# A change to a kernel

A Trainium2 kernel in raw Bass. Each change is traced through the code before it is run; then its result is given, and at the end why.

## The inputs

The reference program's inputs, by name, type and shape:

~~~text
x: float32 [16, 256, 256]
ctx_1024: float32 [16, 256, 256]
mask_BxS2_bk0: bool [16, 256]
L0_attn_ln1_w: float32 [256]
L0_attn_ln1_b: float32 [256]
L0_attn_q_w: float32 [256, 256]
L0_attn_q_b: float32 [256]
L0_attn_k_w: float32 [256, 256]
L0_attn_k_b: float32 [256]
L0_attn_v_w: float32 [256, 256]
L0_attn_v_b: float32 [256]
L0_attn_o_w: float32 [256, 256]
L0_attn_o_b: float32 [256]
L0_attn_ln2_w: float32 [256]
L0_attn_ln2_b: float32 [256]
L0_attn_fc_w: float32 [1024, 256]
L0_attn_fc_b: float32 [1024]
L0_attn_proj_w: float32 [256, 1024]
L0_attn_proj_b: float32 [256]
L0_xattn_Wq: float32 [256, 256]
L0_xattn_bq: float32 [256]
L0_xattn_Wk: float32 [256, 256]
L0_xattn_bk: float32 [256]
L0_xattn_Wv: float32 [256, 256]
L0_xattn_bv: float32 [256]
L0_xattn_Wo: float32 [256, 256]
L0_xattn_bo: float32 [256]
L0_ffn_ew: float32 [6, 3]
L0_ffn_act_w: float32 [6]
L0_ffn_We: float32 [20, 256, 256]
L0_ffn_be: float32 [20, 256]
L0_ffn_Wq: float32 [6, 256, 256]
L0_ffn_Wk: float32 [6, 256, 256]
L0_ffn_Wv: float32 [6, 256, 256]
L0_ffn_Wo: float32 [6, 256, 256]
L0_ffn_ln_g: float32 [256]
L0_ffn_ln_b: float32 [256]
L1_attn_Wq: float32 [256, 256]
L1_attn_Wv: float32 [256, 256]
L1_attn_q_norm_w: float32 [16, 16]
L1_attn_v_norm_w: float32 [16, 16]
L1_xattn_Wq: float32 [256, 256]
L1_xattn_bq: float32 [256]
L1_xattn_Wkv: float32 [512, 256]
L1_xattn_bkv: float32 [512]
L1_xattn_qn_w: float32 [16]
L1_xattn_qn_b: float32 [16]
L1_xattn_kn_w: float32 [16]
L1_xattn_kn_b: float32 [16]
L1_xattn_Wo: float32 [256, 256]
L1_xattn_bo: float32 [256]
L1_ffn_w_freq_real: float32 [256, 256]
L1_ffn_w_freq_imag: float32 [256, 256]
L1_ffn_bias: float32 [256]
~~~

## The kernel

This version passes the check below. Parts that the changes do not touch are left out, as marked.

~~~python
from contextlib import ExitStack
import numpy as np
import concourse.bass as bass
from concourse import mybir
F32 = mybir.dt.float32
BF16 = mybir.dt.bfloat16
U8 = mybir.dt.uint8
ALU = mybir.AluOpType
ACT = mybir.ActivationFunctionType
AX = mybir.AxisListType.X
P = 128
NB = 16
S = 256
D = 256
NS = 3
NC = D // P
NH = 16
DH = D // NH
FH = 8
NODES = 6
MAX_PREV = 5
WINDOW = 64
SPAN = P + WINDOW
MASKED = -1e30
EXP_SET = "natural_log_exp_and_others"
GELU_SET = "gelu_and_others"
def cell_plan():
    plan, first = [], 0
    for c in range(NODES):
        n = min(c + 1, MAX_PREV)
        plan.append(((first + n - 1, first, first + n // 2), (c - 1, c - n, c - n + n // 2)))
        first += n
    return plan
CELL = cell_plan()
W_LOADED = (["a_q", "a_k", "a_v", "a_o"] + [f"fc{j}" for j in range(4)] + [f"proj{j}" for j in range(4)]
# ... lines 36 to 38 left out
W_GROUPS = {"a": (0, 4), "f": (4, 12), "x": (12, 16), "c": (16, 28), "y": (28, 34)}
W_COMPUTED = [f"{n}{c}" for c in range(NODES) for n in ("cq", "ck", "cv")] + ["fourier"]
WSLOT = {n: i for i, n in enumerate(W_LOADED + W_COMPUTED)}
W_SETUP = ["wr", "wi", "cos", "sin", "nsin"] + [f"{n}{c}" for c in range(NODES)
                                                for n in ("eqT", "ekT", "evT", "wq", "wk", "wv")]
NODE_LOADS = ("eqT", "wq", "ekT", "wk", "evT", "wv")
COLS = (["ln1_w", "ln1_b", "ln2_w", "ln2_b"] + [f"fc_b{j}" for j in range(4)] + ["x_bq", "x_bk", "x_bv"]
        + [f"{n}{c}" for c in range(NODES) for n in ("bq", "bk", "bv")]
        + ["r_vw", "r_qw", "y_qw", "y_qb", "y_kw", "y_kb", "y_bv"])
CSLOT = {n: i for i, n in enumerate(COLS)}
ROWS = ["a_qb", "a_kb", "a_vb", "a_ob", "proj_b", "x_bo", "ln_g", "ln_b", "y_bq", "y_bk", "y_bo", "f_b", "n5_b"]
RSLOT = {n: i for i, n in enumerate(ROWS)}
SLOTS = 10
X, CT, XT = 0, 1, 2
RAW, AGAIN, Z = 6, 7, 7
A_QKV, ELU, MIX, BIG1, BIG2 = (3, 4, 5), (6, 7), 6, (7, 8), (9, 2)
X1, Z2, HIDDEN = 4, 5, 6
X_K, X_V, X_Q = (3, 5), (6, 7), 8
HOME = {-1: XT, 0: 1, 1: 5, 2: 7, 3: 5, 4: XT, 5: 9}
C_K, C_V, C_Q = 3, 6, 8
SQUARES, R_Q, R_QT, R_V, STATE, R_OUT = (4, 7), 8, (4, 7), (6, 3), 8, 9
Y_K, Y_K_SQ, Y_KT, MASKS = 5, 7, (4, 7), 8
Y_Q, Y_Q_SQ, Y_QT, Y_V = 9, 5, (1, 5), (6, 3)
CTX = 9
NMT = {"x": 4, "c": 4, "y": 8}
OUT = 7
PIECES = 16
PH = NC * NH // PIECES
PT0 = NS * SLOTS
SETUP0 = 2 * SLOTS
SSLOT = {f"{n}{c}": SETUP0 + 6 * (c % 3) + j for c in range(NODES) for j, n in enumerate(NODE_LOADS)}
SSLOT.update({n: SETUP0 + j for j, n in enumerate(W_SETUP[:5] + ["arT", "aiT"])})
BANKS, PAIRS, HALVES, LONG = 8, 4, 2, 3
SINGLE = range(4, BANKS)
def quad(n):
    if n < 4:
        return "x", None, n // 2, n % 2
    if n < 16:
        return "c", (n - 4) // 2, (n - 4) % 2, None
    return "y", None, (n - 16) // 2, n % 2
def setup_steps():
    steps = []
    def do(engine, op, a, us, *needs, takes=(), frees=()):
        steps.append((engine, op, a, us, needs, takes, frees))
        return engine, op, a
    def folded(op, a, us, engine, out_us, *needs, also=()):
        p = do("PE", op, a, us, *needs, takes=("misc",))
        return do(engine, op, a, out_us, p, *also, frees=((p, 0),))
    w, node, cb, last, scale = {}, {}, [], {}, []
    w["a"] = do("SP", "w", "a", 3.2)
    def fold(c):
        node[c] = do("SP", "node", c, 4.8, *last.get(c - 3, ()))
        for j, n in enumerate("qkv"):
            folded("fold", (n, c), 1.8, "ACT" if j % 2 else "DVE", 0.6, node[c])
        cb.append(folded("cb", c, 1.2, "DVE", 0.2, node[c]))
        last[c] = tuple(("PE", "fold", (n, c)) for n in "qkv") + (("PE", "cb", c),)
# ... lines 95 to 113 left out
def entry_steps():
    steps = []
    def do(engine, op, a, us, *needs, takes=(), frees=()):
        steps.append((engine, op, a, us, needs, takes, frees))
        return engine, op, a
    def through(op, a, us, engine, out_us, *needs, also=()):
        p = do("PE", op, a, us, *needs, takes=("misc",))
        return do(engine, op, a, out_us, p, *also, frees=((p, 0),))
    def layer_norm(n, ready, *also):
        st = do("DVE", "ln_st", n, 0.95, ready)
        r = do("ACT", "ln_r", n, 0.5, st)
        return do("DVE", "ln_n", n, 0.6 if n != 5 else 1.2, r, *also)
    load = do("SP", "load", 0, 2.6)
    kept = do("DVE", "kept", 0, 0.6, load)
# ... lines 128 to 155 left out
    clear = do("POOL", "clear", 0, 1.1, ("PE", "down", 0))
# ... lines 157 to 162 left out
    st_done, nm_done = {}, {}
    def heads(n, q, k, v):
        kind, c, f, par = quad(n)
        b = do("PE", "s", n, 0.95 if kind != "x" else 0.9, q, k, *((nm_done[n - 2],) if n >= 2 else ()),
               takes=("score", "score"))
        maxed = [do("DVE", "s", (n, p), 1.13 if kind != "x" else 0.87, b, frees=((b, p),)) for p in range(2)]
        maxed = [do("DVE", "split", n, 0.3, *maxed)]
        b = do("PE", "nm", n, 0.22, *maxed, *((st_done[n - 2],) if n >= 2 else ()), takes=("misc",))
        nm_done[n] = b
        nm = do("ACT", "nm", n, 0.3, b, frees=((b, 0),))
        s = st_done[n] = do("PE", "st", n, 1.15 if kind != "x" else 1.35, nm, *((st_done[n - 1],) if par == 1 else ()),
                            *(("PE", "fold", (k, c)) for k in "qkv" for c in (4, 5)), ("PE", "cb", 4), ("PE", "cb", 5),
                            takes=("score", "score", "half") + (("ctx",) if par != 1 else ()))
        e = [do("ACT", "exp", (n, p), 0.85 if kind != "x" else 0.67, s, frees=((s, p),)) for p in range(2)]
        pv = do("PE", "pv", n, 1.75 if kind != "x" else 1.4, *e, v, *((("PE", "pv", n - 1),) if par == 1 else ()),
                frees=((s, 2),))
        if par == 0:
            return pv
        opened = s if par is None else st_done[n - 1]
        r = do("ACT", "norm", n, 0.6, pv, kept)
        return do("DVE", "norm", n, 0.4, r, frees=((opened, 3),))
    done = [heads(n, x_q, x_k, x_v) for n in range(4)]
    x_o = through("x_o", 0, 1.75, "DVE", 0.66, done[1], done[3], also=(xb,))
    x = layer_norm(4, x_o)
    node = {-1: through("c_t", 0, 0.44, "ACT", 0.48, x)}
    xl = do("POOL", "x+ln_b", 0, 1.1, node[-1])
    ck, cv = {}, {}
    def keys(c):
        ck[c] = through("ck", c, 1.75, "ACT", 0.72, node[CELL[c][1][1]], ("ACT", "fold", ("k", c)),
                        ("DVE", "cb", c), *((st_done[2 * c + 3],) if c else ()))
    def values(c):
        cv[c] = through("cv", c, 1.75, "ACT", 0.5, node[CELL[c][1][2]], ("DVE", "fold", ("v", c)),
                        *((("PE", "pv", 2 * c + 3),) if c else ()))
    for c in range(NODES):
        cq = through("cq", c, 1.75, "ACT", 0.72, node[c - 1], ("DVE", "fold", ("q", c)), ("DVE", "cb", c))
        if c == 0:
# ... lines 199 to 216 left out
        co = do("PE", "co", c, 1.75, eq, *done)
        node[c] = do("ACT" if c < NODES - 1 else "DVE", "co", c, 0.72, co, *((("PE", "cv", 4),) if c == 3 else ()),
                     ("DVE", "nb" if c < NODES - 1 else "n5", 0), frees=((eq, 0),))
    clear = do("POOL", "clear2", 0, 1.1, ("PE", "pv", 15))
    x = layer_norm(5, node[5], xl)
    x = layer_norm(6, x)
    r_t = through("r_t", 0, 0.44, "ACT", 0.48, x)
    scaled = []
    sums = []
# ... lines 226 to 239 left out
        pv = do("PE", "rpv", f, 0.8, state, m0, m1, frees=((p0, 0),))
# ... lines 241 to 267 left out
    after, left, freed_by = [[] for _ in steps], [0] * len(steps), [[] for _ in steps]
    for n, (_, _, _, _, needs, _, frees) in enumerate(steps):
# ... lines 270 to 276 left out
    first, last = place["SP", "load", 0], place["DVE", "ln_n", 9]
    missing = {(i, n): left[n] for i in range(-1, NB) for n in range(len(steps))}
    cleared = place["PE", "four", 2]
    bank, half, long_held = [True] * BANKS, [True] * HALVES, [0]
    def pick(takes):
        bank_left, half_left, units = list(bank), list(half), []
        for kind in takes:
# ... lines 284 to 301 left out
    def mark(kind, u, is_free):
        if kind == "half":
            half[u] = is_free
        elif kind == "score":
            bank[2 * u] = bank[2 * u + 1] = is_free
        else:
            bank[u] = is_free
            long_held[0] += 0 if kind != "ctx" else -1 if is_free else 1
# ... lines 310 to 357 left out
PLAN = program_plan()
class Dry:
    def _self(self, *a, **k):
        return self
# ... lines 362 to 365 left out
    def __init__(self, sem, step=1):
        self.sem, self.step, self.n = sem, step, 0
def build(nc, x, ctx_in, mask, w_all, w_setup, cols, rows, ew, act_w, out):
    ctx = ExitStack()
    with ctx:
        def sb(name, shape, dt=F32):
            return ctx.enter_context(nc.sbuf_tensor(name, shape, dt))
        def signal(name, step=1):
            return Signal(ctx.enter_context(nc.semaphore(name)), step)
        W = sb("weights", [P, len(WSLOT), NC, D])
        work = sb("work", [P, NS * SLOTS + 8, NC * D])
# ... lines 377 to 386 left out
        em = sb("em", [P, 2])
        m16 = sb("m16", [P, 2])
        eps = sb("eps", [P, 3])
        ones = sb("ones", [P, P])
        ones_bf = sb("ones_bf", [P, P], BF16)
        one_of = sb("one_of", [P, 2, 32])
        ewb = sb("ewb", [P, 3 * NODES])
        ews = sb("ews", [P, NODES, 3])
        actb = sb("actb", [P, NODES])
        cb = sb("cb", [P, 3, NODES, NC])
# ... lines 397 to 406 left out
        pair = [ctx.enter_context(nc.psum_tensor(f"banks{u}", [P, 2, 512], F32)) for u in range(PAIRS)]
        unit = pair + [pair[b // 2][:, b % 2, :] for b in SINGLE]
        small = [dict(
            st=sb(f"st{s}", [P, NC, 6]), mv=sb(f"mv{s}", [P, NC, 2]), lnv=sb(f"lnv{s}", [P, NC]),
            rstd=sb(f"rstd{s}", [P, NC]), head=sb(f"head{s}", [P, 3, NC, NH]),
            nmx=sb(f"nmx{s}", [P, 2, NC, P]),
            kept=sb(f"kept{s}", [P, 3]), mrow8=sb(f"mrow8{s}", [P, S], U8),
        ) for s in range(NS)]
        setup_pe = signal("s_setup_product")
# ... lines 416 to 424 left out
        vec = [signal(f"s_vector{s}") for s in range(NS)]
# ... lines 426 to 433 left out
        counted, home, half_of, before = {}, {}, {}, {}
        def tell(sig, *key):
            sig.n += sig.step
            counted[key] = (sig.sem, sig.n)
            return sig.sem, sig.step
        def when(*key):
            return counted.get(key, (None, 1))
        def at(*key):
            return unit[home.get(key, 0)]
        def freed(*key):
            return evicted[home.get(key, 0)].sem, 1
        def wslot(name):
            return W[:, WSLOT[name], :, :]
        def wflat(name):
            return W[:, WSLOT[name], :, :].rearrange("p c n -> p (c n)")
        def sslot(name):
            return work[:, SSLOT[name], :].rearrange("p (c n) -> p c n", c=NC)
        def c_(name, c):
            return col[:, c, CSLOT[name]:CSLOT[name] + 1]
        def cpair(name):
            return col[:, :, CSLOT[name]]
        def r1(name):
            return row[:, RSLOT[name], :]
        def r_(name):
            return row[:, RSLOT[name], :].unsqueeze(1).broadcast_to([P, NC, D])
        def slot(s, i):
            return work[:, s * SLOTS + i, :].rearrange("p (c n) -> p c n", c=NC)
        def flat(s, i, n=1):
            return work[:, s * SLOTS + i:s * SLOTS + i + n, :].rearrange("p a n -> p (a n)")
        def by_head(s, i):
            return slot(s, i).rearrange("p c (h d) -> p (c h) d", d=DH)
        def parity(t, par):
            return t.rearrange("p c (j w d) -> p (c j) w d", w=2, d=DH)[:, :, par, :]
        def hstat(s, j):
            return small[s]["head"][:, j].rearrange("p c h -> p (c h)")
        def halves(t):
            return t[:, :].rearrange("p (c n) -> p c n", c=NC)
        def of_entry(dram, i):
            return dram[i].rearrange("(c p) n -> p c n", p=P)
        def pt(half, g, n=1):
            return work[:, PT0 + 4 * half + g:PT0 + 4 * half + g + n, :]
        def nmax(s, n, part=0):
            return small[s]["nmx"][:, n % 2].rearrange("p c (g r) -> p g c r", r=32)[:, :, :, part]
        def upper(t):
            return t.bitcast(BF16).rearrange("p (n h) -> p n h", h=2)[:, :, 1]
        def nmax_upper(s, n, part):
            return small[s]["nmx"].bitcast(BF16)[:, n % 2].rearrange("p c (g r h) -> p g c r h", r=32, h=2)[:, :, :, part, 1]
        def stored_nmax(s, n):
            return slot(s, NMT[quad(n)[0]])[:, n % 2, :]
        def queries(kind, kc):
            return slice(kc * WINDOW, kc * WINDOW + SPAN) if kind == "x" else slice(0, S)
        def operands(s, n):
            kind, c, f, par = quad(n)
            if kind == "x":
                return slot(s, X_Q), slot(s, X_K[par]), slot(s, X_V[par])
            if kind == "c":
                return slot(s, C_Q), slot(s, C_K), slot(s, C_V)
            return slot(s, Y_QT[par]), slot(s, Y_KT[par]), slot(s, Y_V[par])
        def ctx_out(s, n):
            kind, c, f, par = quad(n)
            return slot(s, CTX)[:, f, :]
        def mix_views(s, p):
            c, h = p // (PIECES // NC), (p % (PIECES // NC)) * PH
            q = slot(s, A_QKV[0])[:, c, :].rearrange("p (h d) -> p h d", d=DH)[:, h:h + PH, :]
            k = slot(s, A_QKV[1])[:, c, :].rearrange("p (h d) -> p h d", d=DH)
            v = slot(s, A_QKV[2])[:, c, :].rearrange("p (h d) -> p d h", d=DH)
            mix = slot(s, MIX)[:, c, :].rearrange("p (h g) -> p h g", g=NH)[:, h:h + PH, :]
            big1 = flat(s, BIG1[p % 2]).rearrange("p (h g d) -> p h g d", g=NH, d=DH)
            big2 = flat(s, BIG2[p % 2]).rearrange("p (h g d) -> p h g d", g=NH, d=DH)
            return q, k, v, mix, big1, big2
        LN = {1: (X, Z, 0), 2: (X1, Z2, 0), 3: (X, X, 0), 4: (X, X, 0), 5: (HOME[5], HOME[5], 1),
              6: (X, X, 0), 7: (X, X, 0), 8: (X, X, 0), 9: (X, OUT, 0)}
        LN_READY = {1: ("x",), 2: ("a_o",), 3: ("down",), 4: ("x_o",), 5: ("node", 5), 6: ("ln_n", 5),
                    7: ("r_o",), 8: ("y_o",), 9: ("f",)}
        FOURIER = (("arT", (("wr", "cos"), ("wi", "sin")), 1.0), ("aiT", (("wi", "cos"), ("wr", "nsin")), 1.0),
                   ("fourier", (("arT", "cos"), ("aiT", "nsin")), 1.0 / D))
        def tensor(e):
# ... lines 511 to 513 left out
            def once(*key):
                if key not in met:
                    met.add(key)
                    e.wait_ge(*when(*key))
            uses, holder, halves_used, picked = [0] * len(unit), [None] * BANKS, [None] * HALVES, []
            def take(kind, *key):
                u = picked.pop(0)
                for b in (2 * u, 2 * u + 1) if kind == "score" else (u,):
                    if holder[b] and (b % 2 == 0 or kind != "score" or holder[b] != holder[b - 1]):
                        e.wait_ge(evicted[holder[b][0]].sem, holder[b][1])
                uses[u] += 1
                for b in (2 * u, 2 * u + 1) if kind == "score" else (u,):
                    holder[b] = (u, uses[u])
                counted[key], home[key] = (evicted[u].sem, uses[u]), u
                return unit[u]
            def book(i, n):
                half = picked.pop(0)
                half_of[i, n], before[i, n] = half, halves_used[half]
                halves_used[half] = (i, n)
            def transposes(b, src):
                for f in range(NC):
                    for c in range(NC):
                        ins = e.transpose(b[:, f * 256 + c * P:f * 256 + c * P + P],
                                          src[:, c, f * P:f * P + P], ident[:, :])
                return ins
            def tokens(b, w, xin, start=True, stop=True, closed=True):
                for m in range(NC):
                    for k in range(NC):
                        ins = e.matmul(b[:, m * 256:m * 256 + 256], xin[:, k, m * P:m * P + P],
                                       wslot(w)[:, k, :], start=(k == 0 and (m == 0 or closed)) if start else False,
                                       stop=(k == NC - 1 and (m == NC - 1 or closed)) if stop else False)
                return ins
            def features(b, w, xin, start=True, stop=True, closed=True):
                for m in range(NC):
                    for k in range(NC):
                        ins = e.matmul(b[:, m * 256:m * 256 + 256], wslot(w)[:, k, m * P:m * P + P],
                                       xin[:, k, :], start=(k == 0 and (m == 0 or closed)) if start else False,
                                       stop=(k == NC - 1 and (m == NC - 1 or closed)) if stop else False)
                return ins
            def banded(b, count):
                for j in range(count):
                    e.matmul(b[j // 2][:, j % 2, :].rearrange("p (c n) -> p c n", c=NC)[:, :, 0:SPAN], ident_bf[:, :],
                             band[:, :, :], start=True, stop=False)
            def product(b, pairs):
                for m in range(NC):
                    k = 0
                    for left, right in pairs:
                        for kc in range(NC):
                            ins = e.matmul(b[:, m * 256:m * 256 + 256], sslot(left)[:, kc, m * P:m * P + P],
                                           sslot(right)[:, kc, :], start=(k == 0), stop=(k == NC * len(pairs) - 1))
                            k += 1
                return ins
            for i, op, a, units in PLAN["PE"]:
# ... lines 567 to 674 left out
                elif op == "s":
                    kind, c, f, par = quad(a)
                    q, k, v = operands(s, a)
                    if a == 0:
                        e.wait_ge(*when("x_q", i))
                        e.wait_ge(*when("x_k", i))
                    elif a == 16:
                        e.wait_ge(*when("y_q_t", i))
                        e.wait_ge(*when("y_k_t", 1, i))
                    elif kind == "c" and f == 0:
                        e.wait_ge(*when("cq", c, i))
                        e.wait_ge(*when("ck", c, i))
                    b = [take("score", "max", a, 0, i), take("score", "max", a, 1, i)]
# ... lines 688 to 699 left out
                elif op == "nm":
                    e.wait_ge(*when("split", a, i))
                    b = take("misc", "nm", a, i)
                    for c in range(NC):
                        ins = e.transpose(b[:, c * P:c * P + P], small[s]["nmx"][:, a % 2, c, :], ident[:, :])
                    ins.then_inc(*tell(pe[s], "nm mm", a, i))
                elif op == "st":
# ... lines 707 to 715 left out
                    for kc in range(NC):
# ... lines 717 to 722 left out
                        for g in range(4):
# ... lines 724 to 726 left out
                            if kc == NC - 1 and g == 1:
                                ins.then_inc(*tell(pe[s], "st mm", a, 0, i))
                    ins.then_inc(*tell(pe[s], "st mm", a, 1, i))
                elif op == "pv":
                    kind, c, f, par = quad(a)
                    q, k, v = operands(s, a)
                    e.wait_ge(*when("exp", a, 0, i))
                    e.wait_ge(*when("exp", a, 1, i))
                    if kind == "c":
                        if f == 0:
                            e.wait_ge(*when("cv", c, i))
                    elif a % 16 == 0:
                        e.wait_ge(*when(f"{kind}_v", i))
                    first, last = par in (0, None), par in (1, None)
                    b = at("norm", a if last else a + 1, i)
                    half = half_of[i, a]
                    for what in range(2):
                        for kc in range(NC):
                            for g in range(4):
                                left = (v[:, kc, 128 * f + 32 * g:128 * f + 32 * g + 32] if what == 0
                                        else one_of[:, par, :] if par is not None else ones[:, 0:32])
                                right = pt(half, g)[:, 0, :]
                                qq = queries(kind, kc)
                                cut = SPAN if kind == "x" and kc and first else qq.stop
                                for lo, hi in ((qq.start, cut), (cut, qq.stop))[:1 + (cut < qq.stop)]:
                                    ins = e.matmul(b[32 * g:32 * g + 32, what * 256 + lo:what * 256 + hi], left,
                                                   right[:, kc * 256 + lo - qq.start:kc * 256 + hi - qq.start],
                                                   start=(first and what == 0 and kc == 0),
                                                   stop=(last and what == 1 and kc == NC - 1),
                                                   tile_position=(0, 32 * g))
                    ins.then_inc(*tell(pe[s], "pv mm", a, i))
                elif op == "x_o":
                    e.wait_ge(*when("norm", 1, i))
                    e.wait_ge(*when("norm", 3, i))
                    tokens(take("misc", "x_o", i), "x_o", slot(s, CTX)).then_inc(*tell(pe[s], "x_o mm", i))
                elif op == "c_t":
# ... lines 763 to 881 left out
        def vector(e):
# ... lines 883 to 893 left out
            e.wait_ge(*when("ews"))
            e.tensor_scalar(ews[:, :, 0], ews[:, :, 0], float(1.0 / np.sqrt(D // FH)), None, ALU.mult).then_inc(
                *tell(setup_vec, "scales"))
            e.tensor_copy(one_of[:, :, :].rearrange("p w (a d) -> p w a d", d=DH)[:, 0, 0, :], ones[:, 0:DH])
            e.tensor_copy(one_of[:, :, :].rearrange("p w (a d) -> p w a d", d=DH)[:, 1, 1, :], ones[:, 0:DH])
            for par in range(2):
                e.tensor_scalar(xbk[:, par, :], cpair("x_bk"), em[:, par:par + 1], None, ALU.mult)
                e.tensor_scalar(rqw[:, par, :], cpair("r_qw"), em[:, par:par + 1], None, ALU.mult)
# ... lines 902 to 904 left out
                e.tensor_scalar(yqb[:, par:par + 1], c_("y_qb", 0), em[:, par:par + 1], 0.25, ALU.mult, ALU.mult)
            e.tensor_scalar(xbq[:, :], cpair("x_bq"), 0.25, None, ALU.mult).then_inc(*tell(setup_vec, "masked"))
            e.wait_ge(*when("masked"))
            e.tensor_tensor(yqb[:, :], yqb[:, :], m16[:, :], ALU.add)
            e.tensor_tensor(ykb[:, :], ykb[:, :], m16big[:, :], ALU.subtract).then_inc(*tell(setup_vec, "vector set up"))
            e.wait_ge(*when("vector set up"))
            met = set()
            def once(*key):
                if key not in met:
                    met.add(key)
                    e.wait_ge(*when(*key))
            for i, op, a, _ in PLAN["DVE"]:
# ... lines 917 to 925 left out
                    e.tensor_tensor(cb[:, :, a, :], at("cb", a)[:, 0:3 * NC].rearrange("p (i b) -> p i b", i=3),
                                    ews[:, a, :].unsqueeze(2).broadcast_to([P, 3, NC]), ALU.mult).then_inc(
                        *freed("cb", a))
# ... lines 929 to 943 left out
                elif op == "centre":
                    once("weights", "y")
                    for t, n in ((wslot(a).rearrange("p c (h d) -> p (c h) d", d=DH), NC * NH),
                                 (r1(a[:2] + "b" + a[2:]).rearrange("p (h d) -> p h d", d=DH), NH)):
                        ws = wsum[:, :, :].rearrange("p c h -> p (c h)")[:, 0:n]
                        e.tensor_reduce(ws, t, AX, ALU.add).then_inc(*tell(setup_vec, "sums", a, n))
                        e.wait_ge(*when("sums", a, n))
                        e.tensor_scalar(ws, ws, 1.0 / DH, None, ALU.mult).then_inc(*tell(setup_vec, "means", a, n))
                        e.wait_ge(*when("means", a, n))
                        e.tensor_tensor(t, t, ws.unsqueeze(2).broadcast_to([P, n, DH]), ALU.subtract).then_inc(
                            *tell(setup_vec, "centred", a, n))
                        e.wait_ge(*when("centred", a, n))
                elif op == "four":
                    e.wait_ge(*when("four mm", a))
                    e.tensor_scalar(wflat("fourier"), at("four", a), FOURIER[a][2], None, ALU.mult).then_inc(
                        *freed("four", a))
                elif op == "kept":
                    e.wait_ge(*when("mask", i))
                    e.tensor_reduce(t["kept"][:, 0:1], t["mrow8"][:, :], AX, ALU.max).then_inc(*tell(vec[s], "kept", i))
                    e.wait_ge(*when("kept", i))
                    e.reciprocal(t["kept"][:, 1:2], t["kept"][:, 0:1]).then_inc(*tell(vec[s], "kept inverse", i))
                    e.wait_ge(*when("kept inverse", i))
                    e.tensor_scalar(t["kept"][:, 2:3], t["kept"][:, 0:1], t["kept"][:, 1:2], -1.0, ALU.mult, ALU.mult
                                    ).then_inc(*tell(vec[s], "minus kept", i))
                elif op == "ln_st":
                    src = slot(s, LN[a][0])
                    e.wait_ge(*when(*LN_READY[a], i))
                    for c in range(NC):
                        ins = e.bn_stats(t["st"][:, c, :], src[:, c, :])
                    ins.then_inc(*tell(vec[s], "stats", a, i))
                    e.wait_ge(*when("stats", a, i))
                    for c in range(NC):
                        ins = e.bn_aggr(t["mv"][:, c, :], t["st"][:, c, :])
                    ins.then_inc(*tell(vec[s], "moments", a, i))
                elif op == "ln_n":
                    src, dst = slot(s, LN[a][0]), slot(s, LN[a][1])
# ... lines 980 to 982 left out
                    if a == 5:
                        for c in range(NC):
                            ins = e.scalar_tensor_tensor(dst[:, c, :], src[:, c, :], t["mv"][:, c, 0:1], r1("ln_g"),
                                                         ALU.subtract, ALU.mult)
                        ins.then_inc(*tell(vec[s], "ln5 scaled", i))
                        e.wait_ge(*when("ln5 scaled", i))
                        e.wait_ge(*when("x+ln_b", i))
# ... lines 990 to 1016 left out
                elif op == "mixn":
# ... lines 1018 to 1024 left out
                    e.wait_ge(*when("mix sum", PIECES - 2, i))
                    e.wait_ge(*when("mix sum", PIECES - 1, i))
                    e.tensor_tensor(by_head(s, A_QKV[0]), by_head(s, A_QKV[0]), rden.unsqueeze(2).broadcast_to([P, NC * NH, DH]),
                                    ALU.mult).then_inc(*tell(vec[s], "mixed", i))
                elif op == "a_o":
                    e.wait_ge(*when("a_o mm", i))
# ... lines 1031 to 1037 left out
                elif op == "s":
# ... lines 1039 to 1043 left out
                    w = SPAN if kind == "x" else S
                    b = at("max", n, p, i)[:, :, :].rearrange("p j (c n) -> p j c n", c=NC)[:, :, :, 0:w]
                    e.tensor_reduce(nmax(s, n)[:, 2 * p:2 * p + 2, :], b, AX, ALU.max, negate=True).then_inc(
                        *freed("max", n, p, i))
                elif op == "split":
                    for p in range(2):
                        e.wait_ge(*when("max", a, p, i))
                    e.tensor_tensor(nmax(s, a, 1), nmax(s, a, 0), nmax_upper(s, a, 0), ALU.subtract).then_inc(
                        *tell(vec[s], "lower bits", a, i))
                    e.wait_ge(*when("lower bits", a, i))
                    e.tensor_tensor(nmax(s, a, 2), nmax(s, a, 1), nmax_upper(s, a, 1), ALU.subtract).then_inc(
                        *tell(vec[s], "split", a, i))
                elif op == "norm":
                    e.wait_ge(*when("inverse sums", a, i))
                    kind, c, f, par = quad(a)
                    e.tensor_tensor(ctx_out(s, a), at("norm", a, i)[:, 0:S], ctx_out(s, a), ALU.mult).then_inc(
                        *freed("norm", a, i))
                elif op == "co" and a == NODES - 1:
                    e.wait_ge(*when("node mm", a, i))
                    once("n5")
# ... lines 1064 to 1131 left out
        def scalar(e):
            table = [None]
            def use(name):
                if table[0] != name:
                    e.preload_act_table_set(name)
                    table[0] = name
# ... lines 1138 to 1141 left out
            def once(*key):
                if key not in met:
                    met.add(key)
                    e.wait_ge(*when(*key))
            def affine(src, dst, w, bias):
                for c in range(NC):
                    ins = e.activation(dst[:, c, :], halves(src)[:, c, :], ACT.Identity,
                                       scale=w(c) if w else 1.0, bias=bias(c) if bias else 0.0)
                return ins
            def rstd(s, var, lnv, out_, e_, scale, *key):
                use(EXP_SET)
                e.activation(lnv, var, ACT.Ln, bias=eps[:, e_:e_ + 1], scale=scale).then_inc(
                    *tell(act[s], "log variance", *key))
                e.wait_ge(*when("log variance", *key))
                return e.activation(out_, lnv, ACT.Exp, scale=-0.5)
            for i, op, a, _ in PLAN["ACT"]:
# ... lines 1158 to 1226 left out
                elif op == "nm":
                    e.wait_ge(*when("nm mm", a, i))
                    if a >= 2:
                        e.wait_ge(*when("st mm", a - 2, 1, i))
                    e.activation(stored_nmax(s, a), at("nm", a, i)[:, 0:S], ACT.Copy).then_inc(*freed("nm", a, i))
                elif op == "exp":
                    n, p = a
                    kind, c, f, par = quad(n)
                    use(EXP_SET)
                    e.wait_ge(*when("st mm", n, p, i))
                    if p == 0 and before.get((i, n)):
                        ii, nn = before[i, n]
                        e.wait_ge(*(when("pv mm", nn, ii) if not isinstance(nn, str) else when("rpv mm", int(nn[1]), ii)))
                    for c in (4, 5):
                        for k in "qkv":
# ... lines 1242 to 1244 left out
                    src = at("exp", n, p, i)[:, :, :].rearrange("p j (c n) -> p j c n", c=NC)[:, :, :, 0:w]
                    dst = pt(half_of.get((i, n), 0), 2 * p, 2).rearrange("p j (c n) -> p j c n", c=NC)[:, :, :, 0:w]
                    e.activation(dst, src, ACT.Exp).then_inc(*freed("exp", n, p, i))
                elif op == "norm":
                    kind, c, f, par = quad(a)
                    use(EXP_SET)
                    e.wait_ge(*when("pv mm", a, i))
                    e.activation(ctx_out(s, a), at("norm", a, i)[:, S:2 * S], ACT.Ln).then_inc(
                        *tell(act[s], "log sums", a, i))
                    e.wait_ge(*when("log sums", a, i))
                    if kind == "y":
                        e.wait_ge(*when("minus kept", i))
                    e.activation(ctx_out(s, a), ctx_out(s, a), ACT.Exp,
                                 scale=t["kept"][:, 2:3] if kind == "y" else -1.0).then_inc(
                        *tell(act[s], "inverse sums", a, i))
                elif op in ("cq", "ck"):
                    e.wait_ge(*when(f"{op} mm", a, i))
                    once("cb", a)
                    if op == "ck" and a:
                        e.wait_ge(*when("st mm", 2 * a + 3, 1, i))
                    dst = slot(s, C_Q if op == "cq" else C_K)
                    affine(at(op, a, i), dst, None, lambda c: cb[:, "qk".index(op[1]), a, c:c + 1]).then_inc(
                        *freed(op, a, i))
                elif op == "cv":
                    e.wait_ge(*when("cv mm", a, i))
                    if a:
                        e.wait_ge(*when("pv mm", 2 * a + 3, i))
                    e.activation(flat(s, C_V), at("cv", a, i)[:, :], ACT.Copy).then_inc(*freed("cv", a, i))
                elif op == "co" and a < NODES - 1:
                    e.wait_ge(*when("node mm", a, i))
                    once("nb")
                    if a == 3:
                        e.wait_ge(*when("cv mm", 4, i))
                    affine(at("node", a, i), slot(s, HOME[a]), None, lambda c: nb[:, a, c:c + 1]).then_inc(
                        *freed("node", a, i))
                elif op == "r_qv":
                    e.wait_ge(*when("r_qv mm", a, i))
                    if a:
                        e.wait_ge(*when("y_k square sums", i))
                    e.activation(flat(s, SQUARES[a]), at("r_qv", a, i)[:, :], ACT.Square).then_inc(
                        *tell(act[s], "r squares", a, i))
                elif op == "r_ss":
                    e.wait_ge(*when("r sums", a, i))
                    rstd(s, hstat(s, a), hstat(s, a), hstat(s, a), 2, 1.0 / DH, "r", a, i).then_inc(
                        *tell(act[s], "r rstd", a, i))
# ... lines 1290 to 1304 left out
                elif op in ("y_ks", "y_qs"):
                    j = 2 if op == "y_ks" else 0
                    e.wait_ge(*when(f"{op[:3]} square sums", i))
                    rstd(s, hstat(s, j), hstat(s, j), hstat(s, j), 1, 1.0 / DH, op, i).then_inc(
                        *tell(act[s], f"{op[:3]} rstd", i))
# ... lines 1310 to 1316 left out
        def gpsimd(e):
            e.memset(ident[:, :], 0.0)
            e.memset(ident_bf[:, :], 0.0)
            e.memset(band[:, :, :], 0.0)
            e.memset(causal[:, :], 1.0)
            e.memset(same_head[:, :], 1.0)
            e.memset(ones[:, :], 1.0)
            e.memset(ones_bf[:, :], 1.0)
            e.memset(one_of[:, :, :], 0.0)
            e.memset(mark[:, :, :], 0.0)
            e.memset(blocks[:, :, :], 1.0)
            for s in range(NS):
# ... lines 1329 to 1359 left out
            def once(*key):
                if key not in met:
                    met.add(key)
                    e.wait_ge(*when(*key))
            for i, op, a, _ in PLAN["POOL"]:
# ... lines 1365 to 1384 left out
                elif op == "mix2":
# ... lines 1386 to 1389 left out
                    else:
                        e.wait_ge(*when("mix sum", a - 2, i))
                    e.tensor_tensor(big2, mix.unsqueeze(2).broadcast_to([P, PH, DH, NH]),
                                    v.unsqueeze(1).broadcast_to([P, PH, DH, NH]), ALU.mult).then_inc(
# ... lines 1394 to 1407 left out
                    e.memset(flat(s, X_V[0]), 0.0)
                    e.memset(flat(s, X_V[1]), 0.0).then_inc(*tell(pool[s], "cleared", i))
                elif op == "clear2":
                    e.wait_ge(*when("pv mm", 15, i))
                    e.memset(flat(s, R_V[0]), 0.0)
                    e.memset(flat(s, R_V[1]), 0.0).then_inc(*tell(pool[s], "cleared again", i))
                elif op in ("x+x_bo", "x+ln_b", "x+y_bo", "x+f_b"):
# ... lines 1415 to 1420 left out
            def operand(name, sig, *key):
                e.dma_start(sslot(name), w_setup[W_SETUP.index(name)].rearrange("(c p) n -> p c n", p=P)).then_inc(
                    *tell(sig, *key))
# ... lines 1424 to 1478 left out
def kernel(**inputs):
# ... lines 1480 to 1489 left out
    col = {"ln1_w": a["L0_attn_ln1_w"], "ln1_b": a["L0_attn_ln1_b"], "ln2_w": a["L0_attn_ln2_w"],
           "ln2_b": a["L0_attn_ln2_b"], "x_bq": a["L0_xattn_bq"], "x_bk": a["L0_xattn_bk"], "x_bv": a["L0_xattn_bv"],
           "r_vw": a["L1_attn_v_norm_w"].reshape(D), "r_qw": a["L1_attn_q_norm_w"].reshape(D), "y_qw": np.tile(a["L1_xattn_qn_w"], NH),
           "y_qb": np.tile(a["L1_xattn_qn_b"], NH), "y_kw": np.tile(a["L1_xattn_kn_w"], NH),
           "y_kb": np.tile(a["L1_xattn_kn_b"], NH), "y_bv": bkv[D:]}
# ... lines 1495 to 1517 left out
    for name, v in arrays.items():
        v = np.ascontiguousarray(v)
        given[f"in_{name}"] = v
        args.append(nc.dram_tensor(f"in_{name}", v.shape, mybir.dt.from_np(v.dtype), kind="ExternalInput").ap())
    args.append(nc.dram_tensor("out_0", (NB, S, D), F32, kind="ExternalOutput").ap())
# ... lines 1523 to 1526 left out
~~~

## The check

Each version is built for the chip and then run in the instruction-level simulator with its race detector on. The run must end, and the outputs must be finite and agree with the reference within bounds. A version can fail by a data race, a semaphore race, a deadlock, NaN or inf, wrong values, a read of memory that it has not written, or a refusal by the build. The simulator fills memory that was never written with NaN and refuses most reads of bytes that still belong to an earlier tile. The race detector takes semaphore waits and drains, with what follows from them, as order. Queue order serves between TensorE's matmuls and transposes, except in the row-tile case below; on another engine it does not order a compute instruction's write after an earlier compute instruction's read, whatever the distance. It also counts as data races, when nothing orders them, two engines on one PSUM bank and 32-partition quadrant, reads included; two matmuls from different row tiles of one tiling mode into one bank and quadrant; and two Pool instructions in which different Q7 cores both read or both write the same 16 partitions, the cores being counted from each operand's start partition. A wait on an engine's compute instruction covers its earlier compute instructions. Most reads of SBUF or PSUM bytes last written under another tensor's name are refused, padding included.

## Change 1, to the kernel above

~~~diff
--- before.py
+++ after.py
@@ -165,8 +165,9 @@
         kind, c, f, par = quad(n)
         b = do("PE", "s", n, 0.95 if kind != "x" else 0.9, q, k, *((nm_done[n - 2],) if n >= 2 else ()),
                takes=("score", "score"))
-        maxed = [do("DVE", "s", (n, p), 1.13 if kind != "x" else 0.87, b, frees=((b, p),)) for p in range(2)]
-        maxed = [do("DVE", "split", n, 0.3, *maxed)]
+        maxed = [do("DVE", "s", (n, p), 1.16 if kind != "x" else 0.87, b) for p in range(2)]
+        summed = [do("ACT", "sum", (n, p), 1.4 if kind != "x" else 1.25, maxed[p], frees=((b, p),)) for p in range(2)]
+        maxed = [do("DVE", "split", n, 0.45, do("ACT", "ln_sum", n, 0.2, *summed))]
         b = do("PE", "nm", n, 0.22, *maxed, *((st_done[n - 2],) if n >= 2 else ()), takes=("misc",))
         nm_done[n] = b
         nm = do("ACT", "nm", n, 0.3, b, frees=((b, 0),))
@@ -174,13 +175,12 @@
                             *(("PE", "fold", (k, c)) for k in "qkv" for c in (4, 5)), ("PE", "cb", 4), ("PE", "cb", 5),
                             takes=("score", "score", "half") + (("ctx",) if par != 1 else ()))
         e = [do("ACT", "exp", (n, p), 0.85 if kind != "x" else 0.67, s, frees=((s, p),)) for p in range(2)]
-        pv = do("PE", "pv", n, 1.75 if kind != "x" else 1.4, *e, v, *((("PE", "pv", n - 1),) if par == 1 else ()),
+        pv = do("PE", "pv", n, 0.9 if kind != "x" else 0.7, *e, v, *((("PE", "pv", n - 1),) if par == 1 else ()),
                 frees=((s, 2),))
         if par == 0:
             return pv
         opened = s if par is None else st_done[n - 1]
-        r = do("ACT", "norm", n, 0.6, pv, kept)
-        return do("DVE", "norm", n, 0.4, r, frees=((opened, 3),))
+        return do("DVE", "norm", n, 0.4, pv, kept, frees=((opened, 3),))
     done = [heads(n, x_q, x_k, x_v) for n in range(4)]
     x_o = through("x_o", 0, 1.75, "DVE", 0.66, done[1], done[3], also=(xb,))
     x = layer_norm(4, x_o)
@@ -387,9 +387,7 @@
         em = sb("em", [P, 2])
         m16 = sb("m16", [P, 2])
         eps = sb("eps", [P, 3])
-        ones = sb("ones", [P, P])
         ones_bf = sb("ones_bf", [P, P], BF16)
-        one_of = sb("one_of", [P, 2, 32])
         ewb = sb("ewb", [P, 3 * NODES])
         ews = sb("ews", [P, NODES, 3])
         actb = sb("actb", [P, NODES])
@@ -409,7 +407,7 @@
         small = [dict(
             st=sb(f"st{s}", [P, NC, 6]), mv=sb(f"mv{s}", [P, NC, 2]), lnv=sb(f"lnv{s}", [P, NC]),
             rstd=sb(f"rstd{s}", [P, NC]), head=sb(f"head{s}", [P, 3, NC, NH]),
-            nmx=sb(f"nmx{s}", [P, 2, NC, P]),
+            nmx=sb(f"nmx{s}", [P, 2, NC, P]), sums=sb(f"sums{s}", [P, 2, 4, NC]),
             kept=sb(f"kept{s}", [P, 3]), mrow8=sb(f"mrow8{s}", [P, S], U8),
         ) for s in range(NS)]
         setup_pe = signal("s_setup_product")
@@ -740,20 +738,16 @@
                     first, last = par in (0, None), par in (1, None)
                     b = at("norm", a if last else a + 1, i)
                     half = half_of[i, a]
-                    for what in range(2):
-                        for kc in range(NC):
-                            for g in range(4):
-                                left = (v[:, kc, 128 * f + 32 * g:128 * f + 32 * g + 32] if what == 0
-                                        else one_of[:, par, :] if par is not None else ones[:, 0:32])
-                                right = pt(half, g)[:, 0, :]
-                                qq = queries(kind, kc)
-                                cut = SPAN if kind == "x" and kc and first else qq.stop
-                                for lo, hi in ((qq.start, cut), (cut, qq.stop))[:1 + (cut < qq.stop)]:
-                                    ins = e.matmul(b[32 * g:32 * g + 32, what * 256 + lo:what * 256 + hi], left,
-                                                   right[:, kc * 256 + lo - qq.start:kc * 256 + hi - qq.start],
-                                                   start=(first and what == 0 and kc == 0),
-                                                   stop=(last and what == 1 and kc == NC - 1),
-                                                   tile_position=(0, 32 * g))
+                    for kc in range(NC):
+                        for g in range(4):
+                            qq = queries(kind, kc)
+                            cut = SPAN if kind == "x" and kc and first else qq.stop
+                            for lo, hi in ((qq.start, cut), (cut, qq.stop))[:1 + (cut < qq.stop)]:
+                                ins = e.matmul(b[32 * g:32 * g + 32, lo:hi],
+                                               v[:, kc, 128 * f + 32 * g:128 * f + 32 * g + 32],
+                                               pt(half, g)[:, 0, kc * 256 + lo - qq.start:kc * 256 + hi - qq.start],
+                                               start=(first and kc == 0), stop=(last and kc == NC - 1),
+                                               tile_position=(0, 32 * g))
                     ins.then_inc(*tell(pe[s], "pv mm", a, i))
                 elif op == "x_o":
                     e.wait_ge(*when("norm", 1, i))
@@ -894,8 +888,6 @@
             e.wait_ge(*when("ews"))
             e.tensor_scalar(ews[:, :, 0], ews[:, :, 0], float(1.0 / np.sqrt(D // FH)), None, ALU.mult).then_inc(
                 *tell(setup_vec, "scales"))
-            e.tensor_copy(one_of[:, :, :].rearrange("p w (a d) -> p w a d", d=DH)[:, 0, 0, :], ones[:, 0:DH])
-            e.tensor_copy(one_of[:, :, :].rearrange("p w (a d) -> p w a d", d=DH)[:, 1, 1, :], ones[:, 0:DH])
             for par in range(2):
                 e.tensor_scalar(xbk[:, par, :], cpair("x_bk"), em[:, par:par + 1], None, ALU.mult)
                 e.tensor_scalar(rqw[:, par, :], cpair("r_qw"), em[:, par:par + 1], None, ALU.mult)
@@ -963,8 +955,8 @@
                     e.wait_ge(*when("kept", i))
                     e.reciprocal(t["kept"][:, 1:2], t["kept"][:, 0:1]).then_inc(*tell(vec[s], "kept inverse", i))
                     e.wait_ge(*when("kept inverse", i))
-                    e.tensor_scalar(t["kept"][:, 2:3], t["kept"][:, 0:1], t["kept"][:, 1:2], -1.0, ALU.mult, ALU.mult
-                                    ).then_inc(*tell(vec[s], "minus kept", i))
+                    e.tensor_scalar(t["kept"][:, 2:3], t["kept"][:, 0:1], t["kept"][:, 1:2], None, ALU.mult
+                                    ).then_inc(*tell(vec[s], "one if kept", i))
                 elif op == "ln_st":
                     src = slot(s, LN[a][0])
                     e.wait_ge(*when(*LN_READY[a], i))
@@ -1044,20 +1036,25 @@
                     w = SPAN if kind == "x" else S
                     b = at("max", n, p, i)[:, :, :].rearrange("p j (c n) -> p j c n", c=NC)[:, :, :, 0:w]
                     e.tensor_reduce(nmax(s, n)[:, 2 * p:2 * p + 2, :], b, AX, ALU.max, negate=True).then_inc(
-                        *freed("max", n, p, i))
+                        *tell(vec[s], "maxima", n, p, i))
                 elif op == "split":
-                    for p in range(2):
-                        e.wait_ge(*when("max", a, p, i))
+                    e.wait_ge(*when("log sums", a, i))
+                    e.tensor_tensor(nmax(s, a, 0), nmax(s, a, 0), t["sums"][:, a % 2], ALU.subtract).then_inc(
+                        *tell(vec[s], "shifts", a, i))
+                    e.wait_ge(*when("shifts", a, i))
                     e.tensor_tensor(nmax(s, a, 1), nmax(s, a, 0), nmax_upper(s, a, 0), ALU.subtract).then_inc(
                         *tell(vec[s], "lower bits", a, i))
                     e.wait_ge(*when("lower bits", a, i))
                     e.tensor_tensor(nmax(s, a, 2), nmax(s, a, 1), nmax_upper(s, a, 1), ALU.subtract).then_inc(
                         *tell(vec[s], "split", a, i))
                 elif op == "norm":
-                    e.wait_ge(*when("inverse sums", a, i))
-                    kind, c, f, par = quad(a)
-                    e.tensor_tensor(ctx_out(s, a), at("norm", a, i)[:, 0:S], ctx_out(s, a), ALU.mult).then_inc(
-                        *freed("norm", a, i))
+                    e.wait_ge(*when("pv mm", a, i))
+                    if quad(a)[0] == "y":
+                        e.wait_ge(*when("one if kept", i))
+                        ins = e.tensor_scalar(ctx_out(s, a), at("norm", a, i)[:, 0:S], t["kept"][:, 2:3], None, ALU.mult)
+                    else:
+                        ins = e.tensor_copy(ctx_out(s, a), at("norm", a, i)[:, 0:S])
+                    ins.then_inc(*freed("norm", a, i))
                 elif op == "co" and a == NODES - 1:
                     e.wait_ge(*when("node mm", a, i))
                     once("n5")
@@ -1245,18 +1242,23 @@
                     src = at("exp", n, p, i)[:, :, :].rearrange("p j (c n) -> p j c n", c=NC)[:, :, :, 0:w]
                     dst = pt(half_of.get((i, n), 0), 2 * p, 2).rearrange("p j (c n) -> p j c n", c=NC)[:, :, :, 0:w]
                     e.activation(dst, src, ACT.Exp).then_inc(*freed("exp", n, p, i))
-                elif op == "norm":
-                    kind, c, f, par = quad(a)
+                elif op == "sum":
+                    n, p = a
                     use(EXP_SET)
-                    e.wait_ge(*when("pv mm", a, i))
-                    e.activation(ctx_out(s, a), at("norm", a, i)[:, S:2 * S], ACT.Ln).then_inc(
+                    e.wait_ge(*when("maxima", n, p, i))
+                    w = SPAN if quad(n)[0] == "x" else S
+                    for j in range(2):
+                        for c in range(NC):
+                            b = at("max", n, p, i)[:, j, c * 256:c * 256 + w]
+                            ins = e.activation(b, b, ACT.Exp, bias=nmax(s, n)[:, 2 * p + j, c:c + 1],
+                                               accum_out=t["sums"][:, n % 2, 2 * p + j, c:c + 1])
+                    ins.then_inc(*freed("max", n, p, i))
+                elif op == "ln_sum":
+                    use(EXP_SET)
+                    for p in range(2):
+                        e.wait_ge(*when("max", a, p, i))
+                    e.activation(t["sums"][:, a % 2], t["sums"][:, a % 2], ACT.Ln).then_inc(
                         *tell(act[s], "log sums", a, i))
-                    e.wait_ge(*when("log sums", a, i))
-                    if kind == "y":
-                        e.wait_ge(*when("minus kept", i))
-                    e.activation(ctx_out(s, a), ctx_out(s, a), ACT.Exp,
-                                 scale=t["kept"][:, 2:3] if kind == "y" else -1.0).then_inc(
-                        *tell(act[s], "inverse sums", a, i))
                 elif op in ("cq", "ck"):
                     e.wait_ge(*when(f"{op} mm", a, i))
                     once("cb", a)
@@ -1320,9 +1322,7 @@
             e.memset(band[:, :, :], 0.0)
             e.memset(causal[:, :], 1.0)
             e.memset(same_head[:, :], 1.0)
-            e.memset(ones[:, :], 1.0)
             e.memset(ones_bf[:, :], 1.0)
-            e.memset(one_of[:, :, :], 0.0)
             e.memset(mark[:, :, :], 0.0)
             e.memset(blocks[:, :, :], 1.0)
             for s in range(NS):
~~~

### Trace

1. The hunks in order.
- `heads`: the DVE "s" step no longer frees the score pairs. New ACT steps "sum" (n, p), which free `(b, p)`, and "ln_sum" follow it. "split" needs "ln_sum". The ACT "norm" step goes, and DVE "norm" needs `pv` and `kept`.
- Buffers: `ones` and `one_of` go. `sums` [P, 2, 4, NC] comes in, one per `s`.
- PE "pv": the `what` loop goes, so only columns 0..255 of the ctx bank are written.
- DVE setup: the two copies into `one_of` go.
- DVE "kept": the sign is dropped and the key becomes "one if kept".
- DVE "s": signals "maxima" on `vec[s]`. "split": subtracts `sums` first. "norm": a copy, or a multiply by `kept[:, 2:3]`.
- ACT: "sum" and "ln_sum" replace "norm".
- Pool: two memsets go.

2. Space and names. `sums` is 2·4·2·4 = 64 bytes per partition, times 3 is 192. Removed are 512 and 256, so the total shrinks. No printed line still names `ones` or `one_of`. The left-out lines are not visible here and no verdict is drawn from them.

3. The arithmetic. "s" stores −max. "sum" computes exp(score − max) over w keys, with `accum_out` for one query chunk c and one head 2p+j. "ln_sum" takes Ln. "split" forms −max − ln(sum) in part 0, and parts 1 and 2 are its residuals as before. Then exp in the transposed layout gives normalised probabilities, and pv needs no denominator. In x, w = 192: query chunk 0 has keys 0..191, and by `queries` key chunk 0 meets queries 0..191 and key chunk 1 meets 64..255. Query 10 therefore meets keys 0..127 from chunk 0 only, and key 150 would be outside the band, whose MASKED entry gives exp = 0. The sets agree apart from zeros.

4. Are the "s" scores good enough for a denominator, when formerly only a maximum was needed? `operands(s, n)` gives q, k and v for a quad. The matmul lines of "s" and "st" are partly left out, so equal masks in both cannot be read directly. The old denominator came from the st scores times unmasked `one_of`, so the y mask lives in the scores. The printed setup puts mask constants into `yqb` and `ykb`, that is, into the operands. The 0.95 µs of "s" fits fp32 products. Nothing printed shows a difference between the two.

5. "sum", first trip n=0, p=0, j=0, c=0: `b = at("max", 0, 0, i)[:, 0, 0:192]`, input and output the same PSUM fp32 region. The Trainium skill's PSUM page lets ScalarE write 4-byte dtypes there. The bias is `nmax(s, 0)[:, 0, 0:1]`, a [P, 1] SBUF operand. Last trip n=19, p=1, j=1, c=1: columns 256..511 of the second bank, `sums[:, 1, 3, 1:2]`. All eight entries of a parity are written before Ln reads them. For the accumulator, the skill says it adds the results along the free dim; it does not describe the reset between instructions. Each of the four calls has its own destination, and no `sums` value is read as an input before Ln.

6. Is the DVE read of the score banks ordered before the ACT overwrite? "sum" begins with `e.wait_ge(*when("maxima", n, p, i))`, signalled by the `tensor_reduce` that reads that pair. For p=1 the reduce may still run while ACT works on p=0; those are different bank pairs. In SBUF the reduce of p=1 writes columns 64, 96, 192 and 224 of `nmx`, and ACT reads 0, 32, 128 and 160. The elements are disjoint.

7. Does PE reuse a pair too soon? The increment of `evicted[u]` moved from DVE to the last of four ACT instructions, still one per use. `take` waits for `holder[b]`'s count, so use k+1 cannot write before it. The next increment of the same semaphore comes after that PE write, so increments from different engines stay in order. A later matmul with start clears the bits, and ACT's write changes none.

8. `sums` across quads. Sum n+2 overwrites what "shifts" n reads on DVE. Sum n+2 waits for maxima n+2. In the plan "s" n+2 needs `nm_done[n]`, which needs split n, so split n stands earlier on DVE, and a wait on `vec[s]` covers it. Ln waits for `when("max", a, p, i)` for both p, ACT's own increments, which gives the write-to-read order on that engine. "shifts" waits for "log sums".

9. `nmx` in "split". The subtract overwrites part 0, which ACT read as bias; "log sums" comes after every sum. The deleted wait on "max" made the DVE reduce visible to DVE; "log sums" implies "max", which implies "maxima". "lower bits" waits for "shifts". Shapes: [P, 4, NC] against `t["sums"][:, a % 2]` [P, 4, NC].

10. pv by hand. x, par 0: kc=0 writes 0..191 with start; kc=1 writes 64..191 accumulating and 192..255 onto clear bits. par 1: start is False everywhere, over 256 written columns, and kc=1 is one piece 64..255. For c, par is None, so start and stop fall in one call. The quadrant rows 32g..32g+31 are as before. "norm" reads `[:, 0:S]` only, so the unwritten columns 256..511 have no reader there.

11. What went with ACT "norm"? It waited for "pv mm" and "minus kept", and DVE waited for "inverse sums". DVE now waits for "pv mm" directly. That orders its write of `ctx_out` (slot 9) after the PE reads that precede pv: for c, co of the previous node feeds cq of this one; for y, the transposes of `Y_Q` in slot 9 feed the scores. The consumer lines in print, such as x_o, wait for `when("norm", 1, i)` and 3, still DVE increments.

12. `kept[:, 2:3]` moves from an ACT read to a DVE read. Could the next entry's DVE write at the same `s` race with it, since queue order does not help there? `y_o` needs the y norms, and layer norm 8 on DVE waits for `("y_o",)`. The later DVE work thus stands behind a chain that includes norm 19's increment. The read itself has the wait on "one if kept". The value is kept·(1/kept), the old one without its sign.

13. Deadlock. Every new wait has a step edge: maxima with `maxed[p]`, both sums with ln_sum, ln_sum with split, pv and kept with norm. "sum" holds a pair longer but asks for no further bank, so held pairs always drain. `pick` and `program_plan` are partly left out, and no printed line names the removed ACT "norm" step.

14. Tables: Exp and Ln both run after `use(EXP_SET)`, the set with both functions. Each sum includes the maximum's exp(0) = 1, so Ln sees a value near 1 or above.

15. Weighing. No fault follows from the printed lines. The riskiest new access is the in-place Exp in the score banks with the `sums` output; `e.wait_ge(*when("maxima", n, p, i))` before it and the moved `freed("max", n, p, i)` after it close it. What remains open is the left-out score matmuls and uses of removed names. The forecast is a pass.

Verdict before the run: it passes the check (chance of passing: 77 in 100).

### Result

The version failed with a data race.

~~~text
RaceCondition: Single-core race (core 0)
WRITE(work) without proper synchronization with prior op READ(work) which is PE instruction #519, but this WRITE is only synchronized with PE instructions through #510.
Prior Instruction I-725 :  PE Matmult out=[dt.float32@banks0_set+256:[[1024, 128], [1, 256]]] in=[dt.float32@work_set+1792:[[19456, 32], [1, 256]], dt.float32@work_set+4480:[[19456, 32], [1, 128]]] start_tensor_calc=True stop_tensor_calc=True tile_size=(32, 128) tile_position=(0, 0) 
Current Instruction I-31451 : ACT Activation out=[dt.float32@work_set+1792:[[19456, 128], [1, 256]]] in=[dt.float32@banks3_set+256:[[1024, 128], [1, 256]], dt.float32@cb_set+13:[[36, 128], [1, 1]], 1, 0] func=ActivationFunctionType.Identity  update:S[s_evicted6]++1
~~~

## Trying a fix

The ACT write of slot 3, columns 256 to 511, with bias `cb_set+13` is `ck` for cell 0. PE #519 reads those keys 256 wide, with slot 8, feature half 1, stationary, `start` and `stop` true: a cell score with f=1, so quad 5. ACT knows PE only through #510, and the message names the read as the prior instruction, so the read preceded the write. PE waits for `ck` only under `kind == "c" and f == 0`, yet `heads` orders neither "s" 4 before "s" 5, nor the c "st" and "pv" pairs. The new "sum" and "ln_sum" steps and durations likely made the planner swap them. Later `ck` and `cv` writes wait only for the odd quad, and x and y wait once per group. Extra score waits would leave those overwrites open; ordering the plan covers both.

~~~diff
--- before.py
+++ after.py
@@ -165,4 +165,5 @@
         kind, c, f, par = quad(n)
         b = do("PE", "s", n, 0.95 if kind != "x" else 0.9, q, k, *((nm_done[n - 2],) if n >= 2 else ()),
+               *((("PE", "s", n - 1),) if n else ()),
                takes=("score", "score"))
         maxed = [do("DVE", "s", (n, p), 1.16 if kind != "x" else 0.87, b) for p in range(2)]
@@ -172,9 +173,9 @@
         nm_done[n] = b
         nm = do("ACT", "nm", n, 0.3, b, frees=((b, 0),))
-        s = st_done[n] = do("PE", "st", n, 1.15 if kind != "x" else 1.35, nm, *((st_done[n - 1],) if par == 1 else ()),
+        s = st_done[n] = do("PE", "st", n, 1.15 if kind != "x" else 1.35, nm, *((st_done[n - 1],) if n else ()),
                             *(("PE", "fold", (k, c)) for k in "qkv" for c in (4, 5)), ("PE", "cb", 4), ("PE", "cb", 5),
                             takes=("score", "score", "half") + (("ctx",) if par != 1 else ()))
         e = [do("ACT", "exp", (n, p), 0.85 if kind != "x" else 0.67, s, frees=((s, p),)) for p in range(2)]
-        pv = do("PE", "pv", n, 0.9 if kind != "x" else 0.7, *e, v, *((("PE", "pv", n - 1),) if par == 1 else ()),
+        pv = do("PE", "pv", n, 0.9 if kind != "x" else 0.7, *e, v, *((("PE", "pv", n - 1),) if n else ()),
                 frees=((s, 2),))
         if par == 0:
~~~

Each entry's "s", "st" and "pv" now stand in quad order on PE, so the waits at quads 0, 16 and each f=0 quad precede every read, and the odd-quad waits cover both cell quads. Every added need names an earlier step, so no cycle arises, and no buffer or semaphore is added. The plan changes, though, and the left-out planner or another order-dependent line could fail. A pass is more likely than not. Chance of passing: 77 in 100.

The patched version passed the check.

The run confirms that fixed quad order removes the reported race; it was not run on a chip. That the new steps caused the swap stays a guess at left-out planner lines. The "st" and "pv" edges were not tested alone. `if n` also orders "s" 2 behind "s" 1 and "st" 2 behind "st" 1, more than the fault needs, giving up that freedom in the plan. The wait for `x_v` stands only in "pv" 0, and the "pv" edges across pairs put "pv" 2 behind it. The waits still sit on single quads.

## Why change 1 failed

The rule is the one in the Trainium skill's overview: engines synchronise only through semaphores. PE's in-order matmuls carry a wait only to what is issued after it. In the passing kernel the planned order, quad 4's wait first, likely protected quad 5. A chip could be harmed too (not run): nothing stops quad 5 from using stale keys.

The trace in hindsight. No step visited `elif kind == "c" and f == 0:` in PE's "s". Step 8 followed "s" n+2 to `nm_done[n]` and went no further; n against n+1 was never asked. Step 13 found that "Every new wait has a step edge" and stopped there. The question in the other direction was open: whether every edge of a step has a wait in whatever order the plan issues it.

It was assumed without checking that quads are issued in number order. The printed code does not force that: "s" 4 needs `nm_done[2]`, "s" 5 needs `nm_done[3]`, and neither needs the other. For c quads `par` is None, so not even the `par == 1` edges apply.

Step 10 likewise took c's pv calls as self-contained, passing over `if f == 0:` before the "cv" wait. Step 15 named as open only "the left-out score matmuls and uses of removed names"; the issue order set by the partly left-out planner was open too, and the waits that depend on it are in print. Its sentence "No fault follows from the printed lines" was therefore too strong: the printed edges allow "s" 5 before "s" 4, and the printed waits do not protect that order. The patched version supplies the missing edges. The findings of steps 3, 6, 7 and 9 are untouched by these results.

To carry over. When a change adds steps or alters times in a list from which issue order is planned, check each wait placed in only one member of a group, and ask whether an edge forces that member to be issued first.
